# Thinning of the semaphore waits around the feed-forward pipeline of the adaLN block kernel

A Trainium2 kernel in raw Bass, reviewed for correctness before it was run.

## The reference

~~~python
import numpy as np
import jax
import jax.numpy as jnp
def _softmax(x, axis=-1):
    return jax.nn.softmax(x, axis=axis)
def _gelu(x):
    return jax.nn.gelu(x, approximate=True)
def _silu(x):
    return jax.nn.silu(x)
def _sigmoid(x):
    return jax.nn.sigmoid(x)
def _layernorm(x, axis=-1, eps=1e-05):
    m = jnp.mean(x, axis=axis, keepdims=True)
    v = jnp.var(x, axis=axis, keepdims=True)
    return (x - m) / jnp.sqrt(v + eps)
def _scatter_add(tgt, idx, src, axis=0):
    return tgt.at[idx].add(src)
def _segment_sum(src, seg, n):
    return jax.ops.segment_sum(src, seg, n)
kernel_name = 'mk_adaln_d1_jaxref_r8_e2c904'
def setup_inputs(seed: int=0):
    np.random.seed(seed)
    _w = jnp.asarray
    def _L0_attn_setup():
        import jax, jax.numpy as jnp
        import numpy as np
        B, N, D_MODEL = (2, 512, 256)
        H = 4
        KEY_DIM = 128
        DK = KEY_DIM // H
        DV = D_MODEL // H
        CHUNK = 64
        EPS = 1e-05
        def _rope(qk):
            n, d = (qk.shape[1], qk.shape[3])
            inv_freq = 1.0 / 10000.0 ** (jnp.arange(0, d, 2, dtype=jnp.float32) / d)
            freqs = jnp.arange(n, dtype=jnp.float32)[:, None] * inv_freq[None, :]
            cos = jnp.cos(freqs)[None, :, None, :]
            sin = jnp.sin(freqs)[None, :, None, :]
            x1, x2 = (qk[..., :d // 2], qk[..., d // 2:])
            return jnp.concatenate([x1 * cos - x2 * sin, x2 * cos + x1 * sin], axis=-1)
        def _retention_forward(x, Wq, Wk, Wv, Wg, Wo, gnorm_w):
            b, n, dm = x.shape
            dk, dv = (Wq.shape[0] // H, Wv.shape[0] // H)
            q = (x @ Wq.T).reshape(b, n, H, dk)
            k = (x @ Wk.T).reshape(b, n, H, dk)
            q, k = (_rope(q), _rope(k))
            v = (x @ Wv.T).reshape(b, n, H, dv)
            q = q.transpose(0, 2, 1, 3) * dk ** (-0.5)
            k = k.transpose(0, 2, 1, 3)
            v = v.transpose(0, 2, 1, 3)
            gamma = 1.0 - jnp.exp2(-5.0 - jnp.arange(H, dtype=jnp.float32))
            C = CHUNK
            nc = n // C
            qc = q.reshape(b, H, nc, C, dk).transpose(2, 0, 1, 3, 4)
            kc = k.reshape(b, H, nc, C, dk).transpose(2, 0, 1, 3, 4)
            vc = v.reshape(b, H, nc, C, dv).transpose(2, 0, 1, 3, 4)
            i = jnp.arange(C)
            expo = (i[:, None] - i[None, :]).astype(jnp.float32)
            dmask = jnp.where(expo >= 0, gamma[:, None, None] ** expo, 0.0)
            g_in = gamma[:, None] ** (i + 1).astype(jnp.float32)
            g_k = gamma[:, None] ** (C - 1 - i).astype(jnp.float32)
            g_C = gamma ** C
            def step(S, inp):
                qi, ki, vi = inp
                attn = jnp.einsum('bhid,bhjd->bhij', qi, ki) * dmask[None]
                o_intra = jnp.einsum('bhij,bhjv->bhiv', attn, vi)
                o_inter = jnp.einsum('bhid,bhdv->bhiv', qi, S) * g_in[None, :, :, None]
                S_new = S * g_C[None, :, None, None] + jnp.einsum('bhjd,bhjv->bhdv', ki * g_k[None, :, :, None], vi)
                return (S_new, o_intra + o_inter)
            S0 = jnp.zeros((b, H, dk, dv), x.dtype)
            _, oc = jax.lax.scan(step, S0, (qc, kc, vc))
            o = oc.transpose(1, 0, 3, 2, 4).reshape(b, n, H, dv)
            o = o * jax.lax.rsqrt(jnp.mean(o * o, axis=-1, keepdims=True) + EPS) * gnorm_w
            g = jax.nn.silu(x @ Wg.T)
            return o.reshape(b, n, H * dv) * g @ Wo.T
        key = jax.random.key(seed)
        ks = jax.random.split(key, 6)
        s = 0.02
        return {'x': jax.random.normal(ks[0], (B, N, D_MODEL), jnp.float32), 'Wq': jax.random.normal(ks[1], (KEY_DIM, D_MODEL), jnp.float32) * s, 'Wk': jax.random.normal(ks[2], (KEY_DIM, D_MODEL), jnp.float32) * s, 'Wv': jax.random.normal(ks[3], (D_MODEL, D_MODEL), jnp.float32) * s, 'Wg': jax.random.normal(ks[4], (D_MODEL, D_MODEL), jnp.float32) * s, 'Wo': jax.random.normal(ks[5], (D_MODEL, D_MODEL), jnp.float32) * s, 'gnorm_w': jnp.ones((DV,), jnp.float32)}
    _L0_attn_in = _L0_attn_setup()
    def _L0_ffn_setup():
        import jax, jax.numpy as jnp
        import numpy as np
        B, S, D, H = (4, 256, 256, 1024)
        def fwht(x):
            orig_shape = x.shape
            n = orig_shape[-1]
            x = x.reshape(-1, n)
            h = 1
            while h < n:
                xb = x.reshape(-1, n // (2 * h), 2, h)
                a = xb[:, :, 0, :]
                b = xb[:, :, 1, :]
                x = jnp.stack([a + b, a - b], axis=2).reshape(-1, n)
                h *= 2
            scale = jnp.asarray(1.0 / np.sqrt(n), dtype=x.dtype)
            return (x * scale).reshape(orig_shape)
        key = jax.random.key(seed)
        kx, k1, k2, k3 = jax.random.split(key, 4)
        x = jax.random.normal(kx, (B, S, D), dtype=jnp.float32)
        W1 = jax.random.normal(k1, (H, D), dtype=jnp.float32) * (1.0 / np.sqrt(D))
        W2 = jax.random.normal(k2, (D, H), dtype=jnp.float32) * (1.0 / np.sqrt(H))
        W3 = jax.random.normal(k3, (H, D), dtype=jnp.float32) * (1.0 / np.sqrt(D))
        return {'x': x, 'W1': W1, 'W2': W2, 'W3': W3}
    _L0_ffn_in = _L0_ffn_setup()
    _L0_c = _w((lambda *s: np.random.randn(*s).astype(np.float32) * 0.05)(4, 256))
    _L0_wmod = _w((lambda *s: np.random.randn(*s).astype(np.float32) * 0.05)(256, 6 * 256) * 256 ** (-0.5))
    _d = {'L0_attn_x': _L0_attn_in['x'], 'L0_attn_Wq': _L0_attn_in['Wq'], 'L0_attn_Wk': _L0_attn_in['Wk'], 'L0_attn_Wv': _L0_attn_in['Wv'], 'L0_attn_Wg': _L0_attn_in['Wg'], 'L0_attn_Wo': _L0_attn_in['Wo'], 'L0_attn_gnorm_w': _L0_attn_in['gnorm_w'], 'L0_ffn_W1': _L0_ffn_in['W1'], 'L0_ffn_W2': _L0_ffn_in['W2'], 'L0_ffn_W3': _L0_ffn_in['W3'], 'L0_c': _L0_c, 'L0_wmod': _L0_wmod}
    _x0 = _d['L0_attn_x']
    _d['L0_attn_x'] = jax.random.normal(jax.random.fold_in(jax.random.key(seed), 1), (4, 512, 256), dtype=_x0.dtype)
    del _x0
    return _d
def reference(L0_attn_x, L0_attn_Wq, L0_attn_Wk, L0_attn_Wv, L0_attn_Wg, L0_attn_Wo, L0_attn_gnorm_w, L0_ffn_W1, L0_ffn_W2, L0_ffn_W3, L0_c, L0_wmod):
    def _L0_attn_ref(x, Wq, Wk, Wv, Wg, Wo, gnorm_w):
        import jax, jax.numpy as jnp
        import numpy as np
        B, N, D_MODEL = (2, 512, 256)
        H = 4
        KEY_DIM = 128
        DK = KEY_DIM // H
        DV = D_MODEL // H
        CHUNK = 64
        EPS = 1e-05
        def _rope(qk):
            n, d = (qk.shape[1], qk.shape[3])
            inv_freq = 1.0 / 10000.0 ** (jnp.arange(0, d, 2, dtype=jnp.float32) / d)
            freqs = jnp.arange(n, dtype=jnp.float32)[:, None] * inv_freq[None, :]
            cos = jnp.cos(freqs)[None, :, None, :]
            sin = jnp.sin(freqs)[None, :, None, :]
            x1, x2 = (qk[..., :d // 2], qk[..., d // 2:])
            return jnp.concatenate([x1 * cos - x2 * sin, x2 * cos + x1 * sin], axis=-1)
        def _retention_forward(x, Wq, Wk, Wv, Wg, Wo, gnorm_w):
            b, n, dm = x.shape
            dk, dv = (Wq.shape[0] // H, Wv.shape[0] // H)
            q = (x @ Wq.T).reshape(b, n, H, dk)
            k = (x @ Wk.T).reshape(b, n, H, dk)
            q, k = (_rope(q), _rope(k))
            v = (x @ Wv.T).reshape(b, n, H, dv)
            q = q.transpose(0, 2, 1, 3) * dk ** (-0.5)
            k = k.transpose(0, 2, 1, 3)
            v = v.transpose(0, 2, 1, 3)
            gamma = 1.0 - jnp.exp2(-5.0 - jnp.arange(H, dtype=jnp.float32))
            C = CHUNK
            nc = n // C
            qc = q.reshape(b, H, nc, C, dk).transpose(2, 0, 1, 3, 4)
            kc = k.reshape(b, H, nc, C, dk).transpose(2, 0, 1, 3, 4)
            vc = v.reshape(b, H, nc, C, dv).transpose(2, 0, 1, 3, 4)
            i = jnp.arange(C)
            expo = (i[:, None] - i[None, :]).astype(jnp.float32)
            dmask = jnp.where(expo >= 0, gamma[:, None, None] ** expo, 0.0)
            g_in = gamma[:, None] ** (i + 1).astype(jnp.float32)
            g_k = gamma[:, None] ** (C - 1 - i).astype(jnp.float32)
            g_C = gamma ** C
            def step(S, inp):
                qi, ki, vi = inp
                attn = jnp.einsum('bhid,bhjd->bhij', qi, ki) * dmask[None]
                o_intra = jnp.einsum('bhij,bhjv->bhiv', attn, vi)
                o_inter = jnp.einsum('bhid,bhdv->bhiv', qi, S) * g_in[None, :, :, None]
                S_new = S * g_C[None, :, None, None] + jnp.einsum('bhjd,bhjv->bhdv', ki * g_k[None, :, :, None], vi)
                return (S_new, o_intra + o_inter)
            S0 = jnp.zeros((b, H, dk, dv), x.dtype)
            _, oc = jax.lax.scan(step, S0, (qc, kc, vc))
            o = oc.transpose(1, 0, 3, 2, 4).reshape(b, n, H, dv)
            o = o * jax.lax.rsqrt(jnp.mean(o * o, axis=-1, keepdims=True) + EPS) * gnorm_w
            g = jax.nn.silu(x @ Wg.T)
            return o.reshape(b, n, H * dv) * g @ Wo.T
        return _retention_forward(x, Wq, Wk, Wv, Wg, Wo, gnorm_w)
    def _L0_ffn_ref(x, W1, W2, W3):
        import jax, jax.numpy as jnp
        import numpy as np
        B, S, D, H = (4, 256, 256, 1024)
        def fwht(x):
            orig_shape = x.shape
            n = orig_shape[-1]
            x = x.reshape(-1, n)
            h = 1
            while h < n:
                xb = x.reshape(-1, n // (2 * h), 2, h)
                a = xb[:, :, 0, :]
                b = xb[:, :, 1, :]
                x = jnp.stack([a + b, a - b], axis=2).reshape(-1, n)
                h *= 2
            scale = jnp.asarray(1.0 / np.sqrt(n), dtype=x.dtype)
            return (x * scale).reshape(orig_shape)
        up_gate = jnp.einsum('bsd,hd->bsh', x, W1)
        up_lin = jnp.einsum('bsd,hd->bsh', x, W3)
        hidden = jax.nn.silu(up_gate) * up_lin
        hidden = fwht(hidden)
        out = jnp.einsum('bsh,dh->bsd', hidden, W2)
        return out
    x = L0_attn_x
    mod = (_silu(L0_c) @ L0_wmod).reshape(L0_c.shape[0], 6, 1, -1)
    sa, ca, ga, sb, cb, gb = (mod[:, 0], mod[:, 1], mod[:, 2], mod[:, 3], mod[:, 4], mod[:, 5])
    ga = (2 * (ga >= 0) - 1) * jnp.maximum(jnp.abs(ga), 0.25)
    gb = (2 * (gb >= 0) - 1) * jnp.maximum(jnp.abs(gb), 0.25)
    h = _layernorm(x, axis=-1) * (1 + ca) + sa
    x = x + ga * _L0_attn_ref(h, L0_attn_Wq, L0_attn_Wk, L0_attn_Wv, L0_attn_Wg, L0_attn_Wo, L0_attn_gnorm_w)
    h = _layernorm(x, axis=-1) * (1 + cb) + sb
    x = x + gb * _L0_ffn_ref(h, L0_ffn_W1, L0_ffn_W2, L0_ffn_W3)
    return x
_drawn_inputs = setup_inputs
def setup_inputs(seed=0):
    import zlib
    import numpy as np
    out = dict(_drawn_inputs(seed))
    spreads = {'L0_attn_gnorm_w': (1.0, 0.6)}
    factors = {'L0_attn_Wq': 4.004,
     'L0_attn_Wk': 3.987,
     'L0_attn_Wv': 3.97,
     'L0_attn_Wg': 4.022,
     'L0_attn_Wo': 4.001}
    for name, (base, spread) in spreads.items():
        noise = np.random.default_rng([zlib.crc32(name.encode()), seed]).standard_normal(out[name].shape)
        drawn = base * np.exp(spread * noise) if base else spread * noise
        out[name] = jnp.asarray(drawn.astype(out[name].dtype))
    for name, factor in factors.items():
        out[name] = (out[name] * factor).astype(out[name].dtype)
    return out
~~~

## The kernel before

This version passed the check below.

Parts that the change does not touch are left out, as marked.

~~~python
from contextlib import ExitStack
import numpy as np
import concourse.bass as bass
from concourse import mybir
P = 128
B, N, D = 4, 512, 256
HEADS, DK, DV = 4, 32, 64
HID = 1024
TILES = N // P
KC = D // P
QK = 2 * HEADS * DK
VG = 2 * HEADS * DV
HB = HID // P
PIECES = 4
PW = HID // PIECES
EPS = 1e-5
MIN_GATE = 0.25
SA, CA, GA, SB, CB, GB = range(6)
F32 = mybir.dt.float32
F32R = mybir.dt.float32r
ALU = mybir.AluOpType
ACT = mybir.ActivationFunctionType
AX = mybir.AxisListType
C_IDENT, C_CAUSAL, C_HADAMARD, C_BLOCKS, C_END = 0, P, 2 * P, 3 * P, 3 * P + HEADS * DV
# ... lines 25 to 29 left out
def steps(text):
    return [(w[0], int(w[1])) for w in text.split()]
FIRST = steps("M0 R0 T0 X0 P0 P1 G0 P2 P3 J0 Q0 X1 S0 K0 J1 X2 S1 O0 K1 J2 X3 S2 O1 K2 R1 S3 O2 X4 O3 V0 N0 R2 Y0 "
              "W0 H0 W1 R3 L0")
STEADY = steps("T0 U0 P0 U1 P1 D0 P2 U2 P3 D1 Q0 U3 S0 K0 D2 S1 O0 U4 K1 D3 S2 O1 U5 K2 S3 D4 O2 U6 O3 D5 N0 U7 "
               "Y0 D6 W0 W1 D7 L0 F0")
LAST = steps("U0 U1 D0 U2 D1 U3 D2 U4 D3 U5 D4 U6 D5 U7 D6 D7 F0")
# ... lines 37 to 41 left out
def adaln_block_kernel(nc, x, c_t, w_qkvg, w_o, gnorm, w13, w2, wmod, consts, select, cos, sin, out):
    with ExitStack() as ctx:
        def sb(name, shape, dt=F32, scope=ctx):
            return scope.enter_context(nc.sbuf_tensor(name, shape, dt))
        def bank(name):
            return ctx.enter_context(nc.psum_tensor(name, [P, 512], F32))
        def sem(name, per=0):
            return Signal(ctx.enter_context(nc.semaphore(name)), per)
# ... lines 50 to 175 left out
        def _(pe):
            def three(ps, parts, start=True, stop=True):
                ops = [(a, c) for (ah, al), (ch, cl) in parts for a, c in ((ah, ch), (ah, cl), (al, ch))]
                for n, (a, c) in enumerate(ops):
                    mm = pe.matmul(ps, a, c, start=start and n == 0, stop=stop and n == len(ops) - 1,
                                   skip_group_check=True)
                return mm
# ... lines 183 to 191 left out
            def step(kind, k, b, f):
                first = b == 0 if isinstance(b, int) else False
                if kind == "M":
                    pe.wait_ge(in_mod1.sem, 16)
# ... lines 196 to 230 left out
                                         (wqkvg_hi[:, kc, 0:QK], wqkvg_lo[:, kc, 0:QK])) for kc in range(KC)]
                          ).then_inc(t_qk.sem, 1)
                    if k >= 2:
                        pe.wait_ge(d_vlo.sem, d_vlo.after(b, k - 1))
                    three(pvg[k % 2][:, :], [((h1_hi[:, kc, tok], h1_lo[:, kc, tok]),
                                              (wqkvg_hi[:, kc, QK:QK + VG], wqkvg_lo[:, kc, QK:QK + VG]))
                                             for kc in range(KC)]).then_inc(t_vg.sem, 1)
                elif kind == "Q":
                    pe.wait_ge(p_rope.sem, p_rope.after(b, TILES))
                    for t in range(TILES):
                        mm = pe.transpose(pa[:, t * P:(t + 1) * P], qk[:, t, 0:P], ident)
                    mm.then_inc(t_qkt.sem, 1)
                    pe.wait_ge(d_vlo.sem, d_vlo.after(b, TILES - 1))
                    for t in range(TILES):
                        mm = pe.transpose(pb[:, t * P:(t + 1) * P], qk[:, t, P:2 * P], ident)
                    mm.then_inc(t_qkt.sem, 1)
                elif kind == "S":
                    if k == 0:
                        pe.wait_ge(d_qb.sem, d_qb.after(b, 1))
                        pe.wait_ge(a_qb.sem, a_qb.after(b, 1))
                    else:
                        pe.wait_ge(d_p.sem, d_p.after(b, k))
                    three(pc[:, :], [((kt_hi[:, k], kt_lo[:, k]), (qb_hi[:, k], qb_lo[:, k]))]
                          ).then_inc(t_s.sem, 1)
                elif kind == "K":
                    if k == 0:
                        pe.wait_ge(p_k.sem, p_k.after(b, 1))
                    else:
                        pe.wait_ge(d_s.sem, d_s.after(b, k))
                    three(pstate[:, 0:HEADS * DV], [((k_hi[:, k], k_lo[:, k]), (v_hi[:, k], v_lo[:, k]))],
                          start=(k == 0)).then_inc(t_kv.sem, 1)
                elif kind == "O":
                    if k >= 2:
                        pe.wait_ge(d_y0.sem, d_y0.after(b, k - 1))
                    if k:
                        pe.wait_ge(p_s.sem, p_s.after(b, k))
                        three(po[k % 2][:, 0:D], [((qt_hi[:, k], qt_lo[:, k]),
                                                   (s_hi[:, (k - 1) % 2], s_lo[:, (k - 1) % 2]))], stop=False)
                    pe.wait_ge(p_p.sem, p_p.after(b, k + 1))
                    for h in range(HEADS):
                        cols = slice(h * DV, (h + 1) * DV)
                        mm = three(po[k % 2][:, cols], [((p_hi[:, k % 2, h], p_lo[:, k % 2, h]),
                                                         (v_hi[:, k, cols], v_lo[:, k, cols]))],
                                   start=(k == 0 and h == 0), stop=(h == HEADS - 1))
                    mm.then_inc(t_o.sem, 1)
                elif kind == "Y":
                    pe.wait_ge(d_y.sem, d_y.after(b, 1))
                    for kc in range(KC):
                        for t in range(TILES):
                            mm = pe.transpose((pa, pb)[kc][:, t * P:(t + 1) * P],
                                              xn[:, t, kc * P:(kc + 1) * P], ident)
                        mm.then_inc(t_yt.sem, 1)
                elif kind == "W":
                    if k == 0:
                        pe.wait_ge(d_yt.sem, d_yt.after(b, KC))
                        if first:
                            pe.wait_ge(d_wo_lo.sem, 1)
                    for j in range(2):
                        tok = slice((2 * k + j) * P, (2 * k + j + 1) * P)
                        mm = three((pc, pa)[k][:, j * D:(j + 1) * D],
                                   [((h1_hi[:, kc, tok], h1_lo[:, kc, tok]), (wo_hi[:, kc], wo_lo[:, kc]))
                                    for kc in range(KC)])
                    mm.then_inc(t_wo.sem, 1)
                elif kind == "L":
                    pe.wait_ge(d_xn2.sem, d_xn2.after(b, 2))
                    for kc in range(KC):
                        for t in range(TILES):
                            mm = pe.transpose((pb, pc)[kc][:, t * P:(t + 1) * P],
                                              xn[:, t, kc * P:(kc + 1) * P], ident)
                        mm.then_inc(t_xn2.sem, 1)
                elif kind == "H":
                    pe.wait_ge(a_gates.sem, B)
                    pe.wait_ge(d_fly.sem, 1)
                    for n, ps in enumerate(pffn):
                        pe.matmul(ps[:, :], had_r[:], w2_hi[:, 2 * n:2 * n + 2, :], start=True, stop=False)
                        pe.matmul(ps[:, :], had_r[:], w2_lo[:, 2 * n:2 * n + 2, :], start=False, stop=True
                                  ).then_inc(t_had.sem, 1)
                elif kind == "U":
                    if k == 0:
                        pe.wait_ge(p_h2.sem, p_h2.after(f, KC))
                        pe.wait_ge(d_w2.sem, len(pffn))
                        pe.wait_ge(d_w13.sem, PIECES)
                    piece, col = divmod(k * P, PW)
                    for w, ps, read, done in ((0, pu1, a_silu, t_u1), (1, pu3, d_hid, t_u3)):
                        pe.wait_ge(read.sem, read.after(f, k))
                        three(ps[:, :], [((w13_hi[:, piece, w, kc, col:col + P],
                                           w13_lo[:, piece, w, kc, col:col + P]),
                                          (h2_hi[:, kc], h2_lo[:, kc])) for kc in range(KC)]
                              ).then_inc(done.sem, 1)
                elif kind == "D":
                    if k == 0:
                        pe.wait_ge(d_fin.sem, d_fin.after(f, 0))
                    pe.wait_ge(p_hid.sem, p_hid.after(f, k + 1))
                    for t in range(TILES):
                        tok = slice(t * P, (t + 1) * P)
                        mm = three(pacc[t // 2][:, t % 2 * D:(t % 2 + 1) * D],
                                   [((hid_hi[:, k % 2, tok], hid_lo[:, k % 2, tok]), (w2_hi[:, k], w2_lo[:, k]))],
                                   start=(k == 0 and t % 2 == 0), stop=(k == HB - 1))
                    mm.then_inc(t_d.sem, 1)
            run(pe, step)
        @block.vector
        def _(dve):
            def step(kind, k, b, f):
                first = b == 0 if isinstance(b, int) else False
                if kind == "R":
                    dve.wait_ge((in_xr if k else in_x0).sem, 16)
                    if k:
                        dve.wait_ge(d_mv1.sem, k)
                    for t in range(TILES):
                        ins = dve.bn_stats(stats1[:, t, :], xres[:, k, t])
                    ins.then_inc(d_st1.sem, 1)
                    dve.wait_ge(d_st1.sem, k + 1)
                    for t in range(TILES):
                        ins = dve.bn_aggr(mv1[:, k, t], stats1[:, t, :])
                    ins.then_inc(d_mv1.sem, 1)
                elif kind == "M":
                    dve.wait_ge(t_cols1.sem, 1)
                    for n, add in ((0, 0.0), (1, 1.0)):
                        ins = dve.tensor_scalar(mod_cols[:, :, n, :], pu1[:, n * KC * B:(n + 1) * KC * B].rearrange(
                            "p (h b) -> p b h", b=B), add, None, ALU.add)
                    ins.then_inc(d_cols1.sem, 1)
                elif kind == "G":
                    dve.wait_ge(t_cols2.sem, 1)
                    for n, add in ((2, 0.0), (3, 1.0)):
                        ins = dve.tensor_scalar(mod_cols[:, :, n, :], pu1[:, n * KC * B:(n + 1) * KC * B].rearrange(
                            "p (h b) -> p b h", b=B), add, None, ALU.add)
                    ins.then_inc(d_cols2.sem, 1)
                    dve.wait_ge(t_rows.sem, 1)
                    dve.tensor_scalar(gate_row, pu3[0:B, :], 0.0, 2.0, ALU.is_ge, ALU.mult
                                      ).then_inc(d_rows.sem, 1)
                    dve.wait_ge(d_rows.sem, 1)
                    dve.scalar_tensor_tensor(out=gate_size, in0=gate_row, scalar=-1.0, in1=pu3[0:B, :],
                                             op0=ALU.add, op1=ALU.mult).then_inc(d_rows.sem, 1)
                    dve.wait_ge(d_rows.sem, 2)
                    dve.tensor_scalar(gate_size, gate_size, MIN_GATE, None, ALU.max).then_inc(d_rows.sem, 1)
                    dve.wait_ge(d_rows.sem, 3)
                    dve.scalar_tensor_tensor(out=gate_row, in0=gate_row, scalar=-1.0, in1=gate_size,
                                             op0=ALU.add, op1=ALU.mult).then_inc(d_rows.sem, 1)
                elif kind == "X" and k == 0:
                    dve.wait_ge(a_wqkvg.sem, 1)
                    dve.tensor_tensor(wqkvg_lo[:], stage_qkvg[:], wqkvg_hi[:].bitcast(F32), ALU.subtract
                                      ).then_inc(d_wqkvg.sem, 1)
                elif kind == "X":
                    if k == 1:
                        dve.wait_ge(a_wo.sem, 1)
                        dve.tensor_tensor(wo_lo[:], stage_wo[:], wo_hi[:].bitcast(F32), ALU.subtract
                                          ).then_inc(d_wo_lo.sem, 1)
                    dve.wait_ge(a_w13.sem, k)
                    dve.tensor_tensor(w13_lo[:, k - 1], stage_13[:, (k - 1) % 2], w13_hi[:, k - 1].bitcast(F32),
                                      ALU.subtract).then_inc(d_w13.sem, 1)
                elif kind == "V":
                    dve.wait_ge(a_fly.sem, 1)
                    dve.tensor_tensor(w2_lo[:], fly1[:], w2_hi[:].bitcast(F32), ALU.subtract
                                      ).then_inc(d_fly.sem, 1)
                elif kind == "H":
                    for n, ps in enumerate(pffn):
                        dve.wait_ge(a_w2.sem, n + 1)
                        dve.scalar_tensor_tensor(out=w2_lo[:, 2 * n:2 * n + 2, :], in0=ps[:, :].rearrange(
                            "p (n d) -> p n d", n=2), scalar=HID ** -0.5,
                            in1=w2_hi[:, 2 * n:2 * n + 2, :].bitcast(F32), op0=ALU.mult, op1=ALU.subtract
                            ).then_inc(d_w2.sem, 1)
                elif kind == "T":
                    dve.wait_ge(p_rs1.sem, 1 if first else B)
                    if not first:
                        dve.wait_ge(d_mv1.sem, B)
                    dve.wait_ge(d_cols1.sem, 1)
                    dve.tensor_copy(mod_cur[:, 0:2], mod_cols[:, b, 0:2])
                    dve.tensor_copy(rs_cur[:], rs1[:, b])
                    dve.tensor_copy(mv_cur[:], mv1[:, b]).then_inc(d_cur.sem, 1)
                    dve.wait_ge(d_cur.sem, d_cur.after(b, 1))
                    for t in range(TILES):
                        ins = dve.tensor_scalar(xn[:, t], xres[:, b, t], mv_cur[:, t, 0:1], rs_cur[:, t:t + 1],
                                                ALU.subtract, ALU.mult)
                    ins.then_inc(d_xn1.sem, 1)
                    if not first:
# ... lines 406 to 410 left out
                elif kind == "P":
                    if first and k == 0:
                        dve.wait_ge(in_cos.sem, 16)
                        dve.wait_ge(in_sin.sem, 16)
# ... lines 415 to 418 left out
                    halves = [t.rearrange("p (g s e) -> p g s e", s=2, e=DK // 2)
                              for t in (rope_b[:, k % 2], pa[:, 0:QK], sin_sb[:, k])]
                    for s in range(2):
                        ins = dve.tensor_tensor(halves[0][:, :, 1 - s], halves[1][:, :, s], halves[2][:, :, s],
                                                ALU.mult)
                    ins.then_inc(d_rope.sem, 1)
                    dve.wait_ge(a_vg.sem, a_vg.after(b, k + 1))
                    dve.tensor_tensor(v_lo[:, k], pvg[k % 2][:, 0:D], v_hi[:, k].bitcast(F32), ALU.subtract
                                      ).then_inc(d_vlo.sem, 1)
                elif kind == "Q":
                    for n, (ps, hi, lo) in enumerate(((pa, qt_hi, qt_lo), (pb, kt_hi, kt_lo))):
                        dve.wait_ge(a_qkt.sem, a_qkt.after(b, n + 1))
                        dve.tensor_tensor(lo[:], ps[:, :].rearrange("p (t i) -> p t i", t=TILES),
                                          hi[:].bitcast(F32), ALU.subtract).then_inc(d_qkt.sem, 1)
                    if first:
                        dve.wait_ge(p_zero.sem, 2)
                    for h in range(HEADS):
                        rows = slice(h * DK, (h + 1) * DK)
                        ins = dve.tensor_copy(qb_hi[rows, :, h, :], qt_hi[rows].bitcast(F32))
                    ins.then_inc(d_qb.sem, 1)
                elif kind == "S":
                    dve.wait_ge(t_s.sem, t_s.after(b, k + 1))
                    dve.tensor_tensor(p32[:, k % 2], pc[:, :].rearrange("p (h i) -> p h i", h=HEADS),
                                      causal.unsqueeze(1).to_broadcast([P, HEADS, P]), ALU.mult
                                      ).then_inc(d_p.sem, 1)
                elif kind == "K":
                    dve.wait_ge(t_kv.sem, t_kv.after(b, k + 1))
                    if k:
                        dve.wait_ge(p_s.sem, p_s.after(b, k))
                    dve.tensor_tensor(s32[:], pstate[:, 0:HEADS * DV], blocks, ALU.mult).then_inc(d_s.sem, 1)
                elif kind == "O":
                    dve.wait_ge(a_sq.sem, a_sq.after(b, k + 1))
                    dve.wait_ge(p_gg.sem, p_gg.after(b, k + 1))
                    dve.tensor_tensor(xn[:, k], po[k % 2][:, 0:D], gg[:, k], ALU.mult).then_inc(d_y0.sem, 1)
                    dve.reduce_sum(ss[:, k], sq[:, k % 2].rearrange("p (h v) -> p h v", h=HEADS), AX.X
                                   ).then_inc(d_ss.sem, 1)
                elif kind == "N":
                    dve.wait_ge(p_rso.sem, p_rso.after(b, 1))
                    dve.wait_ge(d_y0.sem, d_y0.after(b, TILES))
                    y = xn[:].rearrange("p t (h v) -> p (t h) v", h=HEADS)
                    dve.tensor_tensor(y, y, rso[:].rearrange("p t h -> p (t h)").unsqueeze(2).to_broadcast(
                        [P, TILES * HEADS, DV]), ALU.mult).then_inc(d_y.sem, 1)
                elif kind == "Y":
                    for kc in range(KC):
                        dve.wait_ge(a_yt.sem, a_yt.after(b, kc + 1))
                        dve.tensor_tensor(h1_lo[:, kc], (pa, pb)[kc][:, :], h1_hi[:, kc].bitcast(F32),
                                          ALU.subtract).then_inc(d_yt.sem, 1)
                elif kind == "W":
                    dve.wait_ge(t_wo.sem, t_wo.after(b, k + 1))
                    if first and k == 0:
                        dve.wait_ge(a_gates.sem, B)
                    pair = slice(2 * k, 2 * k + 2)
                    dve.tensor_tensor(tmp[:], (pc, pa)[k][:, :].rearrange("p (t d) -> p t d", t=2),
                                      gates[:, b, 0].unsqueeze(1).to_broadcast([P, 2, D]), ALU.mult
                                      ).then_inc(d_wo.sem, 1)
                    dve.wait_ge(d_wo.sem, d_wo.after(b, k + 1))
                    dve.tensor_tensor(x1[:, pair], xres[:, b, pair], tmp[:], ALU.add).then_inc(d_x1.sem, 1)
                    dve.wait_ge(d_x1.sem, d_x1.after(b, k + 1))
                    for t in (2 * k, 2 * k + 1):
                        ins = dve.bn_stats(stats[:, t, :], x1[:, t])
                    ins.then_inc(d_st2.sem, 1)
                    dve.wait_ge(d_st2.sem, d_st2.after(b, k + 1))
                    dve.tensor_scalar(xres[:, b, pair], x1[:, pair], 1.0, None, ALU.mult)
                    for t in (2 * k, 2 * k + 1):
                        ins = dve.bn_aggr(mv2[:, t], stats[:, t, :])
                    ins.then_inc(d_mv2.sem, 1)
                elif kind == "L":
                    if first:
                        dve.wait_ge(d_cols2.sem, 1)
                    dve.tensor_copy(mod_cur[:, 2:4], mod_cols[:, b, 2:4]).then_inc(d_cur2.sem, 1)
                    for n in range(2):
                        dve.wait_ge(p_rs2.sem, p_rs2.after(b, n + 1))
                        for t in (2 * n, 2 * n + 1):
                            ins = dve.tensor_scalar(xn[:, t], x1[:, t], mv2[:, t, 0:1], rs2[:, t:t + 1],
                                                    ALU.subtract, ALU.mult)
                        ins.then_inc(d_xn2.sem, 1)
                    dve.wait_ge(d_cur2.sem, d_cur2.after(b, 1))
                    for kc in range(KC):
                        dve.wait_ge(t_xn2.sem, t_xn2.after(b, kc + 1))
                        dve.tensor_scalar(h32[:, kc], (pb, pc)[kc][:, :], mod_cur[:, 3, kc:kc + 1],
                                          mod_cur[:, 2, kc:kc + 1], ALU.mult, ALU.add).then_inc(d_h2.sem, 1)
                elif kind == "U":
                    dve.wait_ge(t_u3.sem, t_u3.after(f, k + 1))
                    dve.wait_ge(a_silu.sem, a_silu.after(f, k + 1))
                    if k:
                        dve.wait_ge(p_hid.sem, p_hid.after(f, k - 1))
                    dve.tensor_tensor(hid32[:, k % 2], silu1[:, k % 2], pu3[:, :], ALU.mult
                                      ).then_inc(d_hid.sem, 1)
                elif kind == "F":
                    dve.wait_ge(t_d.sem, t_d.after(f, HB))
                    for n in range(2):
                        pair = slice(2 * n, 2 * n + 2)
                        if n:
                            dve.wait_ge(d_out.sem, d_out.after(f, n))
                        dve.tensor_tensor(tmp[:], pacc[n][:, :].rearrange("p (t d) -> p t d", t=2),
                                          gates[:, f, 1].unsqueeze(1).to_broadcast([P, 2, D]), ALU.mult
                                          ).then_inc(d_fin.sem, 1)
                        dve.wait_ge(d_fin.sem, d_fin.after(f, n + 1))
                        dve.tensor_tensor(xres[:, f, pair], xres[:, f, pair], tmp[:], ALU.add
                                          ).then_inc(d_out.sem, 1)
            run(dve, step)
        @block.scalar
        def _(act):
            act.wait_ge(in_c.sem, 16)
            act.activation(sc_sb[:], c_sb[:], ACT.Silu).then_inc(a_sc.sem, 1)
            act.wait_ge(in_gn.sem, 16)
            act.activation(gnorm_sb[:], gnorm_in[:], ACT.Copy, scale=DV ** 0.5).then_inc(a_gn.sem, 1)
            def step(kind, k, b, f):
                first = b == 0 if isinstance(b, int) else False
                if kind == "X" and k == 0:
                    act.wait_ge(in_wqkvg.sem, 16)
                    act.activation(wqkvg_hi[:], stage_qkvg[:], ACT.Copy).then_inc(a_wqkvg.sem, 1)
                    act.wait_ge(in_cst.sem, 16)
                    act.activation(had_r[:], hadamard, ACT.Copy).then_inc(a_had.sem, 1)
                elif kind == "X":
                    if k == 1:
                        act.wait_ge(in_wo.sem, 16)
                        act.activation(wo_hi[:], stage_wo[:], ACT.Copy).then_inc(a_wo.sem, 1)
                    act.wait_ge(in_w13[k - 1].sem, 16)
                    act.activation(w13_hi[:, k - 1], stage_13[:, (k - 1) % 2], ACT.Copy).then_inc(a_w13.sem, 1)
                elif kind == "G":
                    for n in range(B):
                        act.wait_ge(t_gates.sem, n + 1)
                        act.activation(gates[:, n].rearrange("p g d -> p (g d)"), pffn[n][:, :], ACT.Copy
                                       ).then_inc(a_gates.sem, 1)
                elif kind == "V":
                    act.wait_ge(p_fly.sem, 3)
                    act.activation(w2_hi[:], fly1[:], ACT.Copy).then_inc(a_fly.sem, 1)
                elif kind == "H":
                    act.wait_ge(t_had.sem, len(pffn))
                    for n, ps in enumerate(pffn):
                        act.activation(w2_hi[:, 2 * n:2 * n + 2, :], ps[:, :].rearrange("p (n d) -> p n d", n=2),
                                       ACT.Copy, scale=HID ** -0.5).then_inc(a_w2.sem, 1)
                elif kind == "T":
                    for kc in range(KC):
                        act.wait_ge(d_h1.sem, d_h1.after(b, kc + 1))
                        act.activation(h1_hi[:, kc], h32[:, kc], ACT.Copy).then_inc(a_h1.sem, 1)
                elif kind == "P":
                    act.wait_ge(t_vg.sem, t_vg.after(b, k + 1))
                    act.activation(v_hi[:, k], pvg[k % 2][:, 0:D], ACT.Copy)
                    if k >= 2:
                        act.wait_ge(p_gg.sem, p_gg.after(b, k - 1))
                    act.activation(g32[:, k % 2], pvg[k % 2][:, D:2 * D], ACT.Silu).then_inc(a_vg.sem, 1)
                elif kind == "Q":
                    for n, (ps, hi) in enumerate(((pa, qt_hi), (pb, kt_hi))):
                        act.wait_ge(t_qkt.sem, t_qkt.after(b, n + 1))
                        act.activation(hi[:], ps[:, :].rearrange("p (t i) -> p t i", t=TILES), ACT.Copy
                                       ).then_inc(a_qkt.sem, 1)
                    act.wait_ge(p_rope.sem, p_rope.after(b, TILES))
                    act.activation(k_hi[:], qk[:, :, P:2 * P], ACT.Copy).then_inc(a_k.sem, 1)
                    if first:
                        act.wait_ge(p_zero.sem, 2)
                    act.wait_ge(d_qkt.sem, d_qkt.after(b, 1))
                    for h in range(HEADS):
                        rows = slice(h * DK, (h + 1) * DK)
                        ins = act.activation(qb_lo[rows, :, h, :], qt_lo[rows].bitcast(F32), ACT.Copy)
                    ins.then_inc(a_qb.sem, 1)
                elif kind == "S":
                    act.wait_ge(d_p.sem, d_p.after(b, k + 1))
                    act.activation(p_hi[:, k % 2], p32[:, k % 2], ACT.Copy).then_inc(a_p.sem, 1)
                elif kind == "K":
                    act.wait_ge(d_s.sem, d_s.after(b, k + 1))
                    act.activation(s_hi[:, k % 2], s32[:], ACT.Copy).then_inc(a_s.sem, 1)
                elif kind == "O":
                    act.wait_ge(t_o.sem, t_o.after(b, k + 1))
                    if k >= 2:
                        act.wait_ge(d_ss.sem, d_ss.after(b, k - 1))
                    act.activation(sq[:, k % 2], po[k % 2][:, 0:D], ACT.Square).then_inc(a_sq.sem, 1)
                elif kind == "Y":
                    for kc in range(KC):
                        act.wait_ge(t_yt.sem, t_yt.after(b, kc + 1))
                        act.activation(h1_hi[:, kc], (pa, pb)[kc][:, :], ACT.Copy).then_inc(a_yt.sem, 1)
                elif kind == "L":
                    for kc in range(KC):
                        act.wait_ge(d_h2.sem, d_h2.after(b, kc + 1))
                        act.activation(h2_hi[:, kc], h32[:, kc], ACT.Copy).then_inc(a_h2.sem, 1)
                elif kind == "U":
                    act.wait_ge(t_u1.sem, t_u1.after(f, k + 1))
                    if k:
                        act.wait_ge(d_hid.sem, d_hid.after(f, k - 1))
                    act.activation(silu1[:, k % 2], pu1[:, :], ACT.Silu).then_inc(a_silu.sem, 1)
                    act.wait_ge(d_hid.sem, d_hid.after(f, k + 1))
                    if k:
                        act.wait_ge(t_d.sem, t_d.after(f, k - 1))
                    act.activation(hid_hi[:, k % 2], hid32[:, k % 2], ACT.Copy).then_inc(a_hid.sem, 1)
            run(act, step)
        @block.gpsimd
        def _(pool):
            pool.memset(eps_ln[:], EPS).then_inc(p_mhalf.sem, 1)
            pool.memset(eps_rms[:], DV * EPS).then_inc(p_mhalf.sem, 1)
            pool.memset(mhalf[:], -0.5).then_inc(p_mhalf.sem, 1)
            def step(kind, k, b, f):
                first = b == 0 if isinstance(b, int) else False
                if kind == "R":
                    pool.wait_ge(p_mhalf.sem, 3)
                    pool.wait_ge(d_mv1.sem, k + 1)
                    pool.tensor_tensor(ve1[:, k], mv1[:, k, :, 1], eps_ln[:], ALU.add).then_inc(p_ve1.sem, 1)
                    pool.wait_ge(p_ve1.sem, k + 1)
                    pool.tensor_tensor(rs1[:, k], ve1[:, k], mhalf[:, 0:TILES], ALU.pow).then_inc(p_rs1.sem, 1)
                elif kind == "G":
                    pool.wait_ge(t_rows.sem, 1)
                    pool.wait_ge(d_wqkvg.sem, 1)
                    pool.memset(qb_hi[:].bitcast(F32), 0.0).then_inc(p_zero.sem, 1)
                    pool.memset(qb_lo[:].bitcast(F32), 0.0).then_inc(p_zero.sem, 1)
                elif kind == "J":
                    if k == 0:
                        pool.wait_ge(in_w2.sem, 16)
                    else:
                        pool.wait_ge(p_fly.sem, k)
                    src, dst = (t[:].rearrange("p (g s r) d -> p g s (r d)", s=2, r=2 ** k)
                                for t in ((fly0, fly1), (fly1, fly0))[k % 2])
                    pool.tensor_tensor(dst[:, :, 0], src[:, :, 0], src[:, :, 1], ALU.add)
                    pool.tensor_tensor(dst[:, :, 1], src[:, :, 0], src[:, :, 1], ALU.subtract
                                       ).then_inc(p_fly.sem, 1)
                elif kind == "T":
                    for kc in range(KC):
                        pool.wait_ge(a_h1.sem, a_h1.after(b, kc + 1))
                        pool.tensor_tensor(h1_lo[:, kc], h32[:, kc], h1_hi[:, kc].bitcast(F32), ALU.subtract
                                           ).then_inc(p_h1.sem, 1)
                elif kind == "P":
                    pool.wait_ge(d_rope.sem, d_rope.after(b, k + 1))
                    pool.tensor_tensor(qk[:, k], rope_a[:, k % 2], rope_b[:, k % 2], ALU.add
                                       ).then_inc(p_rope.sem, 1)
                    if first and k == 0:
                        pool.wait_ge(a_gn.sem, 1)
                    pool.wait_ge(a_vg.sem, a_vg.after(b, k + 1))
                    pool.tensor_tensor(gg[:, k].rearrange("p (h v) -> p h v", h=HEADS),
                                       g32[:, k % 2].rearrange("p (h v) -> p h v", h=HEADS),
                                       gnorm_sb[:].unsqueeze(1).to_broadcast([P, HEADS, DV]), ALU.mult
                                       ).then_inc(p_gg.sem, 1)
                elif kind == "Q":
                    pool.wait_ge(a_k.sem, a_k.after(b, 1))
                    pool.tensor_tensor(k_lo[:], qk[:, :, P:2 * P], k_hi[:].bitcast(F32), ALU.subtract
                                       ).then_inc(p_k.sem, 1)
                elif kind == "S":
                    pool.wait_ge(a_p.sem, a_p.after(b, k + 1))
                    pool.tensor_tensor(p_lo[:, k % 2], p32[:, k % 2], p_hi[:, k % 2].bitcast(F32), ALU.subtract
                                       ).then_inc(p_p.sem, 1)
                elif kind == "K":
                    pool.wait_ge(a_s.sem, a_s.after(b, k + 1))
                    pool.tensor_tensor(s_lo[:, k % 2], s32[:], s_hi[:, k % 2].bitcast(F32), ALU.subtract
                                       ).then_inc(p_s.sem, 1)
                elif kind == "N":
                    pool.wait_ge(d_ss.sem, d_ss.after(b, TILES))
                    pool.tensor_tensor(vo[:].rearrange("p t h -> p (t h)"), ss[:].rearrange("p t h -> p (t h)"),
                                       eps_rms[:], ALU.add).then_inc(p_vo.sem, 1)
                    pool.wait_ge(p_vo.sem, p_vo.after(b, 1))
                    pool.tensor_tensor(rso[:].rearrange("p t h -> p (t h)"), vo[:].rearrange("p t h -> p (t h)"),
                                       mhalf[:], ALU.pow).then_inc(p_rso.sem, 1)
                elif kind == "W":
                    pair = slice(2 * k, 2 * k + 2)
                    pool.wait_ge(d_mv2.sem, d_mv2.after(b, k + 1))
                    pool.tensor_tensor(ve2[:, pair], mv2[:, pair, 1], eps_ln[:, 0:2], ALU.add).then_inc(p_ve2.sem, 1)
                    pool.wait_ge(p_ve2.sem, p_ve2.after(b, k + 1))
                    pool.tensor_tensor(rs2[:, pair], ve2[:, pair], mhalf[:, 0:2], ALU.pow).then_inc(p_rs2.sem, 1)
                elif kind == "L":
                    for kc in range(KC):
                        pool.wait_ge(a_h2.sem, a_h2.after(b, kc + 1))
                        pool.tensor_tensor(h2_lo[:, kc], h32[:, kc], h2_hi[:, kc].bitcast(F32), ALU.subtract
                                           ).then_inc(p_h2.sem, 1)
                elif kind == "U":
                    pool.wait_ge(a_hid.sem, a_hid.after(f, k + 1))
                    pool.tensor_tensor(hid_lo[:, k % 2], hid32[:, k % 2], hid_hi[:, k % 2].bitcast(F32),
                                       ALU.subtract).then_inc(p_hid.sem, 1)
            run(pool, step)
def constants():
    i = np.arange(P)
# ... lines 686 to 707 left out
def kernel(L0_attn_x, L0_attn_Wq, L0_attn_Wk, L0_attn_Wv, L0_attn_Wg, L0_attn_Wo, L0_attn_gnorm_w,
# ... lines 709 to 728 left out
    args = [nc.dram_tensor(name, a.shape, mybir.dt.from_np(a.dtype), kind="ExternalInput").ap()
            for name, a in arrays.items()]
    args.append(nc.dram_tensor("out", (B, N, D), F32, kind="ExternalOutput").ap())
# ... lines 732 to 734 left out
~~~

## The change

The change removes waits in the feed-forward steps `U` and `D` that only restate what an engine already knows from the previous block. TensorE no longer waits for the old readers of `pu1` and `pu3` at the first hidden block, and waits on `d_fin` only in the epilogue, where `f` is a Python integer. VectorE and ScalarE start their two-slot reuse waits at `k >= 2`, so that only reuse within one block is guarded explicitly. This saves sequencer work and register-valued waits in the steady trips.

~~~diff
--- before.py
+++ after.py
@@ -311,15 +311,16 @@
                         pe.wait_ge(d_w2.sem, len(pffn))
                         pe.wait_ge(d_w13.sem, PIECES)
                     piece, col = divmod(k * P, PW)
                     for w, ps, read, done in ((0, pu1, a_silu, t_u1), (1, pu3, d_hid, t_u3)):
-                        pe.wait_ge(read.sem, read.after(f, k))
+                        if k:
+                            pe.wait_ge(read.sem, read.after(f, k))
                         three(ps[:, :], [((w13_hi[:, piece, w, kc, col:col + P],
                                            w13_lo[:, piece, w, kc, col:col + P]),
                                           (h2_hi[:, kc], h2_lo[:, kc])) for kc in range(KC)]
                               ).then_inc(done.sem, 1)
                 elif kind == "D":
-                    if k == 0:
+                    if k == 0 and isinstance(f, int):
                         pe.wait_ge(d_fin.sem, d_fin.after(f, 0))
                     pe.wait_ge(p_hid.sem, p_hid.after(f, k + 1))
                     for t in range(TILES):
                         tok = slice(t * P, (t + 1) * P)
@@ -499,9 +500,9 @@
                                           mod_cur[:, 2, kc:kc + 1], ALU.mult, ALU.add).then_inc(d_h2.sem, 1)
                 elif kind == "U":
                     dve.wait_ge(t_u3.sem, t_u3.after(f, k + 1))
                     dve.wait_ge(a_silu.sem, a_silu.after(f, k + 1))
-                    if k:
+                    if k >= 2:
                         dve.wait_ge(p_hid.sem, p_hid.after(f, k - 1))
                     dve.tensor_tensor(hid32[:, k % 2], silu1[:, k % 2], pu3[:, :], ALU.mult
                                       ).then_inc(d_hid.sem, 1)
                 elif kind == "F":
@@ -593,13 +594,13 @@
                         act.wait_ge(d_h2.sem, d_h2.after(b, kc + 1))
                         act.activation(h2_hi[:, kc], h32[:, kc], ACT.Copy).then_inc(a_h2.sem, 1)
                 elif kind == "U":
                     act.wait_ge(t_u1.sem, t_u1.after(f, k + 1))
-                    if k:
+                    if k >= 2:
                         act.wait_ge(d_hid.sem, d_hid.after(f, k - 1))
                     act.activation(silu1[:, k % 2], pu1[:, :], ACT.Silu).then_inc(a_silu.sem, 1)
                     act.wait_ge(d_hid.sem, d_hid.after(f, k + 1))
-                    if k:
+                    if k >= 2:
                         act.wait_ge(t_d.sem, t_d.after(f, k - 1))
                     act.activation(hid_hi[:, k % 2], hid32[:, k % 2], ACT.Copy).then_inc(a_hid.sem, 1)
             run(act, step)
         @block.gpsimd
~~~

## The check

The check is the build for the chip, then a run in the instruction-level simulator with its race detector on. The run must end, and the outputs must be finite and agree with the reference within bounds. The ways it can end:

A. it passes
B. a data race: two accesses to the same memory (SBUF, PSUM or DRAM) that nothing orders, a PSUM bank conflict among them
C. a semaphore race: a wait that different increments can meet, or an increment or clear that is not ordered with a wait and can change what the wait sees
D. deadlock or hang: instructions wait on each other for ever, whether the build finds the cycle, the simulator stops, or the run times out
E. NaN or inf turns up in an output or on the way
F. wrong values: finite, but they differ from the reference by more than the check allows
G. a read of memory that was never written or still holds another tile's data, or an access out of bounds
H. the build refuses the kernel: no space, an operand or instruction that the hardware rules do not allow, or a check of the builder such as low-precision accumulation
I. the chip stops the program with an error

## The review, before the run

Every removed wait has a target of the form `after(f, 0)`, the total reached when block f-1 finished. With `HB = 8` that is 8f, or 2f for `d_fin`. For f = 0 each target is zero, so nothing is lost there, even if feed-forward buffers share space with staging buffers. The question is whether each event is still ordered for f = 1, 2 and 3 by another chain. The omitted lines (`run`, `Signal`, TensorE's `T`) are taken to give in-order steps and `after(b, n) = b*per + n`.

**`pu1`, `pu3` at U0 (TensorE writes).** The old readers are ScalarE's Silu and VectorE's multiply at (f-1, 7). Both `STEADY` and `LAST` put D7 of f-1 before U0 of f on TensorE. D7 runs `pe.wait_ge(p_hid.sem, p_hid.after(f, k + 1))`, which is 8f in these terms. GpSimd reaches that count after `a_hid`. ScalarE raises `a_hid` after `d_hid.after(f, k + 1)`, and VectorE raises `d_hid` after `a_silu.after(f, k + 1)`. So `p_hid = 8f` implies `d_hid = 8f` and `a_silu = 8f`, and both bank reads are over. For f = 0, `pe.wait_ge(d_w2.sem, len(pffn))` remains after the Hadamard evacuation.

**`pacc` at D0 (TensorE writes).** The old reader is VectorE's F0 of f-1. F0 itself executes `dve.wait_ge(d_fin.sem, d_fin.after(f, n + 1))` for n = 0 and 1, so VectorE has seen both reads complete before leaving F0. U0 of f follows F0 of f-1 on VectorE. D0 still waits for `p_hid.after(f, 1)`, which needs `a_hid`, then `d_hid(f, 1)`, which VectorE issues after that wait. The order therefore holds in the loop, and in `LAST` even without the retained `d_fin` wait (value 6).

**`hid32` slot 1 at k = 1 (VectorE writes).** The old readers are ScalarE and GpSimd at (f-1, 7). VectorE waits for `t_u3.after(f, 2)`, raised by TensorE after D7 of f-1 saw `p_hid = 8f`. F0's wait on `t_d` gives the same fact. At k = 2 the wait is `p_hid.after(f, 1)`, the read of k = 0, which is the right slot. Slot 0 at k = 0 had no explicit wait before and is covered by the same chain.

**`silu1` slot 1 at k = 1 (ScalarE writes).** The old reader is the multiply at (f-1, 7). ScalarE itself waited for `d_hid = 8f` in U7 of f-1, so the removed wait repeated a known value.

**`hid_hi`, `hid_lo` slot 1 at k = 1.** The old reader is TensorE's D7 of f-1. This place deserves the least trust, because no adjacent `t_d` wait runs at k = 1 any more. ScalarE still waits for `d_hid.after(f, 2)`. VectorE issued that after F0 of f-1, which opens with `dve.wait_ge(t_d.sem, t_d.after(f, HB))`, that is 8f. The matmul reads are therefore complete before the copy into `hid_hi`. GpSimd writes `hid_lo` after `a_hid` and inherits the order. `LAST` keeps this chain, since F0 of f = 2 precedes U0 of f = 3. At k = 2, `t_d.after(f, 1)` covers D0, the true previous user of slot 0.

**Interleaving.** In both lists U1 precedes D0, so k = 1 must not need D0 of the same block. It uses the other slot and does not. U2 comes after D0 on TensorE, and ScalarE's `t_d.after(f, 1)` can be met. Removing waits cannot create a cycle.

**Semaphores.** No increment was added, moved or removed. Each affected semaphore has one producing engine and monotone targets, so no new increment can meet a wait.

**Attention banks.** The removed waits could have ordered other accesses incidentally. Each is implied by knowledge its engine holds before the next dependent access, so no ordering is lost.

**PSUM flags, shapes, numerics.** `start=(k == 0 and t % 2 == 0)` is unchanged, so each `pacc` bank is cleared once per block. As the Trainium skill's page "PSUM — Partial Sum Buffer" states, that clear covers the bank's written quadrants. The second half then overwrites on clear bits, as before. No arithmetic or operand changes.

Chances: A 94%, B 3%, C 0.8%, D 0.6%, E 0.2%, F 0.6%, G 0.3%, H 0.4%, I 0.1%.

Forecast: A

## The result

The version passed the check.

## Which parts matter

Each of these was run through the same check:

- the change without its part at lines 315 to 315 (from `pe.wait_ge(read.sem, read.after(f, k))`) of the kernel before: passed the check
- the change without its part at lines 321 to 321 (from `if k == 0:`) of the kernel before: passed the check
- the change without its part at lines 503 to 503 (from `if k:`) of the kernel before: passed the check

## Why

Every wait that was dropped had the target `after(f, 0)`. That is the total reached when block f-1 ended: 0 for f = 0, and 8f for f = 1 to 3, or 2f for `d_fin`. These figures take `after(b, n)` as b*per + n, because that definition is left out. What has to hold is that each engine learns the same fact by another route before its next dependent access.

**`pu1` and `pu3` at `U0`.** On TensorE, D7 of block f-1 precedes U0 of block f, because one pass over a step list follows another. D7 executes `pe.wait_ge(p_hid.sem, p_hid.after(f, k + 1))`, which reaches 8f. GpSimd raises `p_hid` after `a_hid`, ScalarE raises `a_hid` after `d_hid`, and VectorE raises `d_hid` after `a_silu`. Both banks have therefore been read before U0 writes them.

The guard `if k:` is as wide as it may be. `STEADY` and `LAST` place U1 before D0, so at k = 1 no D wait has yet told TensorE of this block's readers. With `if k >= 2:` there, U1 could overwrite `pu1` while the Silu of k = 0 still reads it (not run).

**`pacc` at `D0`.** The earlier reader is F0 of block f-1 on VectorE. F0 runs `dve.wait_ge(d_fin.sem, d_fin.after(f, n + 1))` for both halves, so VectorE does not leave F0 before both reads are done. D0 waits for `p_hid.after(f, 1)`, which needs the first `d_hid` of block f, issued by VectorE after F0.

This chain depends on F0 preceding the next U0. If F0 were moved behind the next trip's U0 and P0, D0 could start while `pacc` was still being read, and where `f` is not an integer no `d_fin` wait would stop it (not run).

**`hid32`, slot 1, at k = 1.** VectorE waits for `t_u3.after(f, k + 1)`. That increment belongs to a matmul that follows D7 of f-1, where TensorE had seen `p_hid` at 8f. The reads by ScalarE and GpSimd are then over. F0's wait on `t_d` gives the same fact, since D7 itself waited for `p_hid`.

**`hid_hi` and `hid_lo`, slot 1, at k = 1.** The readers are the matmuls of D7 of f-1. F0 opens with `dve.wait_ge(t_d.sem, t_d.after(f, HB))`. ScalarE waits for `d_hid.after(f, k + 1)`, raised by VectorE after F0, before it writes `hid_hi`. GpSimd writes `hid_lo` after `a_hid` and inherits the order.

**`silu1`, slot 1, at k = 1.** ScalarE had already waited for `d_hid` at 8f in U7 of f-1, so the dropped wait repeated a value it knew.

**What the runs settle.** The whole change passed with the race detector on, so the detector found no unordered access in that run. The three runs with a part left out each put the waits of that part back, and they passed too. They show that the restored waits do no harm and that none of these three parts had to accompany the rest, but they do not show which chain does the work. The two ScalarE guards were not run separately. The chains above come from the code, with `run`, `Signal` and some steps left out. Whether the change saves any time is not shown.

## On a chip

The pass does not exercise the chip's own timing, where, by the Trainium skill's page "PSUM — Partial Sum Buffer", overlapping accesses by two engines to one bank and quadrant raise an error instead of stalling. The same page says an increment attached to an engine instruction fires on completion, and the printed chains use such increments, so they should carry over. No run on a chip is shown.

## The review in hindsight

The forecast was right. The deciding step was reading each dropped wait as a total of the previous block and then naming the chain that replaces it, above all "VectorE issued that after F0 of f-1, which opens with" the `t_d` wait. That closed the `hid_hi` slot, where ScalarE's own `t_d` wait no longer applies at k = 1. Checking that U1 precedes D0 in both lists was also needed, since it decides which reuse can be covered by D0.

One wording is loose: "Both `STEADY` and `LAST` put D7 of f-1 before U0 of f". D7 of f-1 lies near the end of one list pass and U0 near the start of the next, so the order comes from the passes following each other. The conclusion is unaffected. The review also did not say how narrow the `if k:` guard on TensorE is: the wait at k = 1 cannot be dropped with the schedule as it stands.

## What to carry to other kernels

When a wait is removed as redundant, write its target as a number and name another chain that ends in a wait or an explicit drain executed by the same engine before its next dependent access. Check that chain across the boundary between loop trips, using the order of steps on each engine, because the order may rest on the step list. A passing run with one wait restored does not prove that the wait was needed or that a particular chain replaces it.
